# A change to a kernel

A Trainium2 kernel in raw Bass. Each change is traced through the code before it is run; then its result is given, and at the end why.

## The inputs

From the reference program:

~~~python
kernel_name = 'mk_seq_postln_d2_jaxref_r8_107ed4'
~~~

The reference program's inputs, by name, type and shape:

~~~text
L0_attn_x: float32 [16, 256, 128]
L0_attn_W_qkv: float32 [128, 384]
L0_attn_b_qkv: float32 [384]
L0_attn_W_proj: float32 [128, 128]
L0_attn_b_proj: float32 [128]
L0_ffn_q_nw: float32 [255, 128]
L0_ffn_q_nb: float32 [255]
L0_ffn_q_w1: float32 [256, 128, 16]
L0_ffn_q_b1: float32 [256, 16]
L0_ffn_q_w2: float32 [256, 16, 128]
L0_ffn_q_b2: float32 [256, 128]
L0_ffn_k_nw: float32 [255, 128]
L0_ffn_k_nb: float32 [255]
L0_ffn_k_w1: float32 [256, 128, 16]
L0_ffn_k_b1: float32 [256, 16]
L0_ffn_k_w2: float32 [256, 16, 128]
L0_ffn_k_b2: float32 [256, 128]
L0_ffn_v_nw: float32 [255, 128]
L0_ffn_v_nb: float32 [255]
L0_ffn_v_w1: float32 [256, 128, 16]
L0_ffn_v_b1: float32 [256, 16]
L0_ffn_v_w2: float32 [256, 16, 128]
L0_ffn_v_b2: float32 [256, 128]
L0_ffn_f_nw: float32 [255, 128]
L0_ffn_f_nb: float32 [255]
L0_ffn_f_w1: float32 [256, 128, 16]
L0_ffn_f_b1: float32 [256, 16]
L0_ffn_f_w2: float32 [256, 16, 128]
L0_ffn_f_b2: float32 [256, 128]
L1_attn_Wg: float32 [128, 128]
L1_attn_bg: float32 [128]
L1_attn_Wv: float32 [128, 128]
L1_attn_bv: float32 [128]
L1_attn_Wd: float32 [128, 128]
L1_attn_bd: float32 [128]
L1_ffn_Wqkv: float32 [6, 128, 3072]
L1_ffn_q_scale: float32 [6, 64]
L1_ffn_k_scale: float32 [6, 64]
L1_ffn_Wo: float32 [6, 1024, 128]
L1_ffn_ln_g: float32 [6, 128]
L1_ffn_ln_b: float32 [6, 128]
L1_ffn_W1: float32 [6, 128, 682]
L1_ffn_b1: float32 [6, 682]
L1_ffn_W2: float32 [6, 341, 128]
L1_ffn_b2: float32 [6, 128]
~~~

## The kernel

This version passes the check below. Parts that the changes do not touch are left out, as marked.

~~~python
from contextlib import ExitStack
import numpy as np
import concourse.bass as bass
from concourse import mybir
F32 = mybir.dt.float32
BF16 = mybir.dt.bfloat16
F32R = mybir.dt.float32r
U32 = mybir.dt.uint32
I32 = mybir.dt.int32
ALU = mybir.AluOpType
ACT = mybir.ActivationFunctionType
AX_X = mybir.AxisListType.X
SEQS = 16
T = 256
D = 128
PAD = 34
STRIDE = PAD + T
# ... lines 18 to 21 left out
        def _(pool):
            for semaphore in semaphores[0::4]:
                pool.sem_clear(semaphore)
        @block.vector
        def _(dve):
            for semaphore in semaphores[1::4]:
                dve.sem_clear(semaphore)
        @block.scalar
        def _(act):
            for semaphore in semaphores[2::4]:
                act.sem_clear(semaphore)
        @block.sync
        def _(sp):
            for semaphore in semaphores[3::4]:
                sp.sem_clear(semaphore)
A_HEADS = 16
A_DH = D // A_HEADS
A_G = 4
A_GP = 8
# ... lines 41 to 46 left out
def causal_attention(nc, dram, X, rows_dram, ident):
    with ExitStack() as ctx:
        def sb(name, shape, dt=F32):
            return ctx.enter_context(nc.sbuf_tensor("a_" + name, shape, dt))
# ... lines 51 to 62 left out
        mean_w = sb("mean_w", [128, 128])
        eps = sb("eps", [128, 1])
# ... lines 65 to 81 left out
        xc = sb("xc", [128, T])
        xsq = sb("xsq", [128, T])
        std = sb("std", [128, 2])
        rstd = sb("rstd", [128, 2])
        zeros = sb("zeros", [128, 16 * ROW])
        banks = [ctx.enter_context(nc.psum_tensor(f"a_bank{i}", [128, 512], F32)) for i in range(8)]
# ... lines 88 to 92 left out
        def wait(eng, name, seq, per=1, part=None):
# ... lines 94 to 96 left out
        block = ctx.enter_context(nc.Block())
# ... lines 98 to 250 left out
            def mean(t):
                if not live(t):
                    return
                wait(pe, "r_ready", t)
                nc.tensor.matmul(banks[7][:, 0:T], mean_w[:], r[:], start=True, stop=True).then_inc(s["mean_done"], 1)
# ... lines 256 to 262 left out
            def spread(t):
                if not live(t):
                    return
                wait(pe, "rstd_ready", t)
                for half in range(2):
                    mm = nc.tensor.matmul(banks[7][:, 128 * half:128 * half + 128], rstd[:, half:half + 1].to_broadcast([128, 128]), ident[:],
                                          start=True, stop=True)
                mm.then_inc(s["spread_done"], 1)
# ... lines 271 to 302 left out
        def _(act):
            act.wait_ge(s["bias_done"], 1)
            act.wait_ge(s["memset_done"], 5)
            def first_piece(k, job):
# ... lines 307 to 310 left out
                for g in range(2):
                    G = 2 * (job % 4) + g
# ... lines 313 to 396 left out
                nc.gpsimd.tensor_tensor(xsq[:], xc[:], xc[:], ALU.mult).then_inc(s["xsq_ready"], 1)
# ... lines 398 to 401 left out
                    pool.sem_inc(s["gate"], 1)
# ... lines 403 to 408 left out
        def _(dve):
# ... lines 410 to 413 left out
            def rest_of(k, job):
# ... lines 415 to 421 left out
                for g in range(2):
                    G = 2 * (job % 4) + g
# ... lines 424 to 484 left out
            def residual(t):
                if not live(t):
                    return
                wait(dve, "out_done", t)
                wait(dve, "mean_done", t - 1)
                nc.vector.scalar_tensor_tensor(r[:], banks[7][:, 0:T], p_bias[:, 0:1], X[:, t, PAD:], ALU.add, ALU.add)\
                    .then_inc(s["r_ready"], 1)
# ... lines 492 to 496 left out
                nc.vector.tensor_tensor(xc[:], r[:], banks[7][:, 0:T], ALU.subtract).then_inc(s["xc_ready"], 1)
# ... lines 498 to 507 left out
                nc.vector.tensor_tensor(X[:, t, PAD:], xc[:], banks[7][:, 0:T], ALU.mult).then_inc(s["x_ready"], 1)
# ... lines 509 to 540 left out
    bias = np.zeros((2, A_GP, 2, 8, A_DH), np.float32)
    bias[..., :n, :] = b[0:2]
    bias = bias.reshape(2, A_GP, 2, 64)
# ... lines 544 to 558 left out
        for block, piece in enumerate(pieces):
# ... lines 560 to 565 left out
LEAVES = 2 ** DEPTH
# ... lines 567 to 569 left out
CHUNKS = 32
CHUNK_LEAVES = LEAVES // CHUNKS
SLOTS = 64
SG = 4
SGROUPS = SLOTS // SG
NT = SEQS * T // 128
PIECES = 3
BROWS = CHUNK_LEAVES * (PIECES + 1)
ROW = D + BROWS // 2
SRING = 2
UNROLL = 4
PARTS = 4
WIDE = 2 * SG
BATCH = 2
NB = SEQS // BATCH
BT = BATCH * T
BTILES = BT // 128
def standardise(nc, dram, X, XN, ident):
    with ExitStack() as ctx:
        def sb(name, shape, dt=F32):
            return ctx.enter_context(nc.sbuf_tensor("n_" + name, shape, dt))
        mean_w = sb("mean_w", [128, 128])
        var_w = sb("var_w", [128, 1])
        eps = sb("eps", [128, 1])
        xc = sb("xc", [128, 4, BT])
        xsq = sb("xsq", [128, 3, BT])
# ... lines 596 to 598 left out
        ps = ctx.enter_context(nc.psum_tensor("n_ps", [128, 2, 512], F32))
        ps_var = ctx.enter_context(nc.psum_tensor("n_var", [128, 2, 512], F32))
# ... lines 601 to 604 left out
        block = ctx.enter_context(nc.Block())
        @block.tensor
        def _(pe):
            pe.wait_ge(s["memset_done"], 3)
            def mean(b):
                if b >= 2:
                    pe.wait_ge(s["xc_ready"], b - 1)
                nc.tensor.matmul(ps[:, b % 2, :], mean_w[:], X[:, BATCH * b:BATCH * b + BATCH, PAD:], start=True, stop=True)\
                    .then_inc(s["mean_done"], 1)
            def var(b):
                pe.wait_ge(s["xsq_ready"], b + 1)
                if b >= 2:
                    pe.wait_ge(s["sd_ready"], b - 1)
                for t in range(BTILES):
                    mm = nc.tensor.matmul(ps_var[:, b % 2, t:t + 1], xsq[:, b % 3, 128 * t:128 * t + 128], var_w[:],
                                          start=True, stop=True)
                mm.then_inc(s["var_done"], 1)
            def spread(b):
                pe.wait_ge(s["inv_ready"], b + 1)
                if b >= 2:
                    pe.wait_ge(s["xn_ready"], b - 1)
                for t in range(BTILES):
                    mm = nc.tensor.matmul(ps_inv[:, b % 2, 128 * t:128 * t + 128], inv[:, b % 2, t:t + 1].to_broadcast([128, 128]),
                                          ident[:], start=True, stop=True)
                mm.then_inc(s["spread_done"], 1)
# ... lines 630 to 655 left out
                nc.gpsimd.tensor_tensor(xsq[:, b % 3, :], xc[:, b % 4, :], xc[:, b % 4, :], ALU.mult).then_inc(s["xsq_ready"], 1)
        @block.vector
        def _(dve):
            def centre(b):
                dve.wait_ge(s["mean_done"], b + 1)
                if b >= 4:
                    dve.wait_ge(s["xn_ready"], b - 3)
                nc.vector.tensor_tensor(xc[:, b % 4, :].rearrange("p (s t) -> p s t", t=T), X[:, BATCH * b:BATCH * b + BATCH, PAD:],
                                        ps[:, b % 2, :].rearrange("p (s t) -> p s t", t=T), ALU.subtract).then_inc(s["xc_ready"], 1)
# ... lines 665 to 669 left out
            def scaled(b):
                dve.wait_ge(s["spread_done"], b + 1)
                nc.vector.tensor_tensor(XN[:, BT * b:BT * b + BT], xc[:, b % 4, :], ps_inv[:, b % 2, :], ALU.mult).then_inc(s["xn_ready"], 1)
# ... lines 673 to 679 left out
def routed_feed_forwards(nc, dram, src, modules, act_func, rows_dram, out_dram, scattered, gathered, bias_dram, table, pos, ident):
    with ExitStack() as ctx:
        n_mod = len(modules)
        tag = modules[0][0]
        def sb(name, shape, dt=F32):
            return ctx.enter_context(nc.sbuf_tensor(f"{tag}_{name}", shape, dt))
# ... lines 686 to 740 left out
        py = ctx.enter_context(nc.psum_tensor(f"{tag}_ps_y", [128, 512], F32))
# ... lines 742 to 747 left out
        block = ctx.enter_context(nc.Block())
# ... lines 749 to 829 left out
        def _(pe):
# ... lines 831 to 862 left out
            def counts(m, h):
# ... lines 864 to 875 left out
                part = oc_sets[:, m % 2, 16 * h:16 * h + 16, :].rearrange("p c t -> p (c t)")
# ... lines 877 to 957 left out
        def _(act):
# ... lines 959 to 981 left out
            def turned(q, u):
                act.wait_ge(s["xt_done"], q + 1)
                if not isinstance(q, int) or q >= 2:
                    act.wait_ge(s["hid_done"], q - 1)
                nc.scalar.activation(xT[:, u % 2, :], px[:], ACT.Copy).then_inc(s["xt_ready"], 1)
                if not isinstance(q, int) or q >= 4:
                    act.wait_ge(s["out_done"], q - 3)
                nc.scalar.activation(ohT[:, u, :], pl[0:BROWS, :], ACT.Copy).then_inc(s["oh_ready"], 1)
# ... lines 990 to 1070 left out
        def _(dve):
# ... lines 1072 to 1079 left out
            def places(m, h):
# ... lines 1081 to 1083 left out
                part = place[:, half, :].rearrange("p c t -> p (c t)")
# ... lines 1085 to 1135 left out
            def slot_weights(m, q, u):
# ... lines 1137 to 1141 left out
                for j in range(SG):
                    nc.vector.tensor_copy(W1[:, u % 2, j, :], table[:, bass.ds(field(packed, j), 1), 0:128].rearrange("p o n -> p (o n)"))\
                        .then_inc(s["w1_ready"], 1)
                    leaf = (packed >> 6 * j) & (CHUNKS - 1)
# ... lines 1146 to 1195 left out
def gather_rows(nc, target, source, pos, m, arrived):
    for t in range(NT):
        nc.gpsimd.indirect_dma_start(target[:, t, :], None, source, bass.IndirectOffsetOnAxis(ap=pos[:, m, t:t + 1], axis=0))\
            .then_inc(arrived[t // (NT // PARTS)], 16)
def leaf_attention(nc, XN, Q, K, V, v_dram, pos, v_arrived, ident):
    with ExitStack() as ctx:
        def sb(name, shape, dt=F32):
            return ctx.enter_context(nc.sbuf_tensor("t_" + name, shape, dt))
# ... lines 1204 to 1219 left out
        block = ctx.enter_context(nc.Block())
        @block.gpsimd
        def _(pool):
            gather_rows(nc, V, v_dram, pos, 2, v_arrived)
            for part in range(PARTS):
                pool.wait_ge(v_arrived[part], 16 * NT // PARTS)
        @block.tensor
        def _(pe):
            def turned(k):
                if k >= 2:
                    pe.wait_ge(s["qk_ready"], k - 1)
                for n, rows in enumerate((Q, K)):
                    for t in range(2):
                        at = 256 * n + 128 * t
                        mm = nc.tensor.transpose(ps_qk[:, k % 2, at:at + 128], rows[:, 2 * k + t, :], ident[:])
                mm.then_inc(s["tq_done"], 1)
# ... lines 1236 to 1271 left out
        def _(act):
            def turned(k):
                act.wait_ge(s["tq_done"], k + 1)
                if k >= 2:
                    act.wait_ge(s["s_done"], k - 1)
                nc.scalar.activation(QK[:, k % 2, :], ps_qk[:, k % 2, :], ACT.Copy).then_inc(s["qk_ready"], 1)
# ... lines 1278 to 1297 left out
        def _(dve):
            def maxima(k):
# ... lines 1300 to 1305 left out
                nc.vector.tensor_scalar(nm[:, k % 2], mx[:, k % 2], -scale, None, ALU.mult).then_inc(s["nm_ready"], 1)
            def normalised(k):
                dve.wait_ge(s["p_ready"], 2 * k + 2)
                nc.vector.reciprocal(rden[:, k % 2], den[:, k % 2]).then_inc(s["rden_ready"], 1)
# ... lines 1310 to 1312 left out
                for t in range(2):
                    nc.vector.tensor_scalar(Pn[:, k % 2, t, :], P[:, k % 2, t, :], rden[:, k % 2, t:t + 1], None, ALU.mult)\
                        .then_inc(s["pn_ready"], 1)
            def residual(k):
                dve.wait_ge(s["o_done"], k + 1)
                part = XN[:, k * T:(k + 1) * T]
                nc.vector.tensor_tensor(part, part, ps_o[:, k % 2, 0:T], ALU.add).then_inc(s["y_ready"], 1)
            for i in range(SEQS + 3):
                if 1 <= i < SEQS + 1:
                    maxima(i - 1)
                if 1 <= i < SEQS + 1:
# ... lines 1324 to 1330 stand in the diff
        mean_w = sb("mean_w", [128, 128])
        eps = sb("eps", [128, 1])
        r = sb("r", [128, 3, BT])
        xc = sb("xc", [128, 4, BT])
        xsq = sb("xsq", [128, 3, BT])
        std = sb("std", [128, 2, BTILES])
        rstd = sb("rstd", [128, 2, BTILES])
# ... lines 1338 to 1349 stand in the diff
        def flat(t):
# ... lines 1351 to 1371 stand in the diff
                    pe.wait_ge(s["xc_ready"], b - 1)
                nc.tensor.matmul(ps[:, b % 2, :], mean_w[:], r[:, b % 3, :], start=True, stop=True).then_inc(s["mean_done"], 1)
            def var(b):
                pe.wait_ge(s["xsq_ready"], b + 1)
                if b >= 2:
                    pe.wait_ge(s["std_ready"], b - 1)
                for t in range(BTILES):
                    mm = nc.tensor.matmul(ps_var[:, b % 2, t:t + 1], xsq[:, b % 3, 128 * t:128 * t + 128], mean_w[:, 0:1],
                                          start=True, stop=True)
                mm.then_inc(s["var_done"], 1)
            def spread(b):
                pe.wait_ge(s["rstd_ready"], b + 1)
                if b >= 2:
                    pe.wait_ge(s["x_ready"], b - 1)
                for t in range(BTILES):
                    mm = nc.tensor.matmul(ps_rstd[:, b % 2, 128 * t:128 * t + 128], rstd[:, b % 2, t:t + 1].to_broadcast([128, 128]),
# ... lines 1388 to 1395 stand in the diff
                    var(i - 3)
                if i >= 4:
                    spread(i - 4)
        @block.scalar
        def _(act):
            act.wait_ge(s["memset_done"], 2)
            def squared(b):
                act.wait_ge(s["xc_ready"], b + 1)
                if b >= 3:
                    act.wait_ge(s["var_done"], b - 2)
                nc.scalar.activation(xsq[:, b % 3, :], xc[:, b % 4, :], ACT.Square).then_inc(s["xsq_ready"], 1)
            def deviation(b):
                act.wait_ge(s["var_done"], b + 1)
                if b >= 2:
                    act.wait_ge(s["rstd_ready"], b - 1)
                nc.scalar.activation(std[:, b % 2, :], ps_var[:, b % 2, 0:BTILES], ACT.Sqrt, bias=eps[:, 0:1]).then_inc(s["std_ready"], 1)
            for i in range(NB + 2):
                if i < NB:
                    squared(i)
                if i >= 2:
                    deviation(i - 2)
        @block.gpsimd
# ... lines 1418 to 1446 stand in the diff
                if b >= 4:
                    dve.wait_ge(s["x_ready"], b - 3)
                nc.vector.tensor_tensor(xc[:, b % 4, :], r[:, b % 3, :], ps[:, b % 2, :], ALU.subtract).then_inc(s["xc_ready"], 1)
            def inverse(b):
                dve.wait_ge(s["std_ready"], b + 1)
                if b >= 2:
                    dve.wait_ge(s["spread_done"], b - 1)
                nc.vector.reciprocal(rstd[:, b % 2, :], std[:, b % 2, :]).then_inc(s["rstd_ready"], 1)
# ... lines 1455 to 1475 stand in the diff
        half = CHUNKS // 2
        K = table[:, 0:half, :].rearrange("p c (a d) -> p (c a) d", d=D)
        V = table[:, half:CHUNKS, :].rearrange("p c (a d) -> p (c a) d", d=D)
        standardise(nc, dram, X, XN, ident)
        routed_feed_forwards(nc, dram, XN, [("q", Q, 1), ("k", K, 0), ("v", V, 1)], ACT.Relu, rows_dram, out_dram,
# ... lines 1481 to 1487 stand in the diff
        a = lambda n: np.asarray(i[f"L0_ffn_{m}_{n}"])
        nw = np.zeros((LEAVES, D), np.float32)
        nw[:LEAVES - 1] = a("nw")
        nb = np.zeros(LEAVES, np.float32)
# ... lines 1492 to 1494 left out
        w = np.zeros((CHUNKS, D, 2, 128), np.float32)
        w[:, :, 0] = a("w1").reshape(CHUNKS, CHUNK_LEAVES, D, LW).transpose(0, 2, 1, 3).reshape(CHUNKS, D, 128)
        w[:, :, 1] = a("w2").reshape(CHUNKS, 128, D)
        out[m + "_w"] = w.reshape(CHUNKS, D, 256).transpose(1, 0, 2)
        b = np.zeros((CHUNKS, CHUNK_LEAVES, 2, 128), np.float32)
        for leaf in range(CHUNK_LEAVES):
# ... lines 1501 to 1504 left out
def constants_b():
    paths = np.zeros((LEAVES, LEAVES), np.float32)
    for leaf in range(LEAVES):
# ... lines 1508 to 1513 left out
    leaf = np.arange(LEAVES)
    sel = np.concatenate([leaf[:, None] // CHUNK_LEAVES == np.arange(CHUNKS),
                          leaf[:, None] % CHUNK_LEAVES == np.arange(BROWS) % CHUNK_LEAVES], 1)
# ... lines 1517 to 1519 left out
    return {"paths": b(paths.reshape(2, 128, LEAVES).transpose(1, 0, 2)),
            "not_rights": 1.0 - rights.reshape(2, 128).T,
            "leaf_sel": b(sel.astype(np.float32).reshape(2, 128, CHUNKS + BROWS).transpose(1, 0, 2)),
            "later_rows": b(-np.tril(np.ones((128, 128), np.float32))),
            "slot_no": b(np.arange(SLOTS, dtype=np.float32)[None, :]),
            "slot_power": np.float32(64.0) ** (np.arange(SLOTS, dtype=np.float32) % SG)[None, :],
# ... lines 1526 to 1552 stand in the diff
        block = ctx.enter_context(nc.Block())
        def pair(b):
# ... lines 1555 to 1572 stand in the diff
                    pe.wait_ge(s["xc_ready"], b)
                nc.tensor.matmul(ps_mean[:], mean_w[:], r[:, b % 2, :], start=True, stop=True).then_inc(s["mean_done"], 1)
            def var(b):
                pe.wait_ge(s["xsq_ready"], b + 1)
# ... lines 1577 to 1583 stand in the diff
                if b >= 1:
                    pe.wait_ge(s["x_ready"], b)
                for t in range(BTILES):
# ... lines 1587 to 1604 stand in the diff
                    act.wait_ge(s["u_ready"], b - 1)
# ... lines 1606 to 1650 stand in the diff
                    dve.wait_ge(s["r_ready"], b)
# ... lines 1652 to 1657 stand in the diff
                    dve.wait_ge(s["xc_ready"], b - 1)
                nc.vector.tensor_tensor(flat(r[:, b % 2, :]), pair(b), flat(h[:]), ALU.add).then_inc(s["r_ready"], 1)
# ... lines 1660 to 1669 stand in the diff
                    dve.wait_ge(s["spread_done"], b - 1)
# ... lines 1671 to 1686 stand in the diff
LAYERS = 6
TILES = LAYERS * SEQS * 2
HEADS = 16
DH = 64
# ... lines 1691 to 1695 left out
HROWS = [128, 128, HID - 256]
HEAD_COLS = HP * DH
CHUNK_OF = {"q1": 0, "k0": 1, "q0": 2, "k1": 3, "v0": 4, "v1": 5}
W_CHUNKS = len(CHUNK_OF)
# ... lines 1700 to 1709 stand in the diff
        Wo = sb("d_Wo", [128, HP, 128])
        W1a = sb("d_W1a", [128, HID])
        W1g = sb("d_W1g", [128, HID])
        W2 = sb("d_W2", [128, HCH, 128])
# ... lines 1714 to 1721 left out
        ident = sb("d_ident", [128, 128])
        centre = sb("d_centre", [128, 128])
        eps = sb("d_eps", [128, 1])
# ... lines 1725 to 1750 left out
        xsq = sb("d_xsq", [128, 128])
        xsq_sum = sb("d_xsq_sum", [128, 1])
        std = sb("d_std", [128, 1])
# ... lines 1754 to 1756 left out
        G = sb("d_G", [128, HCH, 128])
        H = sb("d_H", [128, HCH, 128])
        pair = [ctx.enter_context(nc.psum_tensor(f"d_pair{i}", [128, 2, 512], F32)) for i in range(4)]
# ... lines 1760 to 1772 left out
        def wait(eng, name, t, ahead=0, per=1, part=None):
# ... lines 1774 to 1776 left out
            eng.wait_ge(s[name], tile * per + (per if part is None else part) + (X_READY_AHEAD if name == "x_ready" else 0))
# ... lines 1778 to 1851 left out
        def heads(flat):
            return flat.rearrange("p (h d) -> p h d", d=DH)
        def flat_pair(ps):
            return ps[:].rearrange("p a n -> p (a n)")
# ... lines 1856 to 1861 stand in the diff
            sp.dma_start(mask_rows[:], dram["window_rows"]).then_inc(s["consts_in"], 16)
            sp.dma_start(centre[:], dram["centre"]).then_inc(s["consts_in"], 16)
# ... lines 1864 to 1873 stand in the diff
            def spread(t):
                if not t.live:
                    return
                wait(sp, "v0_ready", t)
                sp.sem_inc(s["gate_sp"], 1)
                wait(sp, "v1_ready", t)
                sp.sem_inc(s["gate_sp"], 1)
                wait(sp, "pv_done", t, -2)
                sp.sem_inc(s["gate_sp"], 1)
# ... lines 1883 to 2082 left out
                nc.tensor.matmul(centred_bank[:, 0:128], xs2[:], centre[:], start=True, stop=True).then_inc(s["mean_done"], 1)
# ... lines 2084 to 2149 left out
        def _(act):
            act.wait_ge(s["memset_done"], 5)
            def squares(t, half, qk, j):
                if not t.live:
                    return
                ps = (q_pair, k_pair)[half]
# ... lines 2156 to 2238 left out
            def gate(t):
# ... lines 2240 to 2246 left out
                for c in range(HCH):
                    r = HROWS[c]
                    nc.scalar.activation(G[0:r, c, :], gate_bank[0:r, 128 * c:128 * c + 128], ACT.Gelu,
                                         bias=vecs_g[0:r, c:c + 1]).then_inc(s["g_ready"], 1)
# ... lines 2251 to 2346 left out
        def _(dve):
            dve.sem_inc(s["x_ready"], X_READY_AHEAD)
# ... lines 2349 to 2374 left out
            def rotated(t, half, qk, j):
                if not t.live:
                    return
                ps = (q_pair, k_pair)[half]
# ... lines 2379 to 2448 left out
            def gated(t):
# ... lines 2450 to 2487 left out
def constants():
# ... lines 2489 to 2513 left out
    centre = np.eye(128, dtype=np.float32) - np.float32(1.0 / 128)
# ... lines 2515 to 2535 left out
def build(nc, dram, out):
    with ExitStack() as ctx:
        X = ctx.enter_context(nc.sbuf_tensor("X", [128, SEQS, STRIDE], F32))
        ident = ctx.enter_context(nc.sbuf_tensor("ident", [128, 128], F32))
        C_W = ctx.enter_context(nc.sbuf_tensor("c_W", [128, 3, 128], F32))
        C_bias = ctx.enter_context(nc.sbuf_tensor("c_bias", [128, 3], F32))
        s_in = ctx.enter_context(nc.semaphore("x_in"))
        s_const = ctx.enter_context(nc.semaphore("const_in"))
        s_out = ctx.enter_context(nc.semaphore("x_out"))
        with nc.Block() as block:
            @block.sync
            def _(sp):
                sp.dma_start(X[:, :, PAD:], dram["x"].rearrange("d (b t) -> d b t", t=T)).then_inc(s_in, 16)
                sp.dma_start(ident[:], dram["ident"]).then_inc(s_const, 16)
                sp.dma_start(C_W[:], dram["C_W"]).then_inc(s_const, 16)
                sp.dma_start(C_bias[:], dram["C_bias"]).then_inc(s_const, 16)
                sp.wait_ge(s_in, 16)
                sp.wait_ge(s_const, 48)
        rows_dram = [nc.dram_tensor(f"leaf_rows{n}", (SLOTS * 128, ROW), F32).ap() for n in range(3)]
        out_dram = [nc.dram_tensor(f"leaf_out{n}", (SLOTS * 128, D), F32).ap() for n in range(3)]
        scattered = [ctx.enter_context(nc.semaphore(f"leaf_scattered_{name}")) for name in "qkvf"]
        gathered = [ctx.enter_context(nc.semaphore(f"leaf_gathered_{name}")) for name in "qk"]
# ... lines 2558 to 2572 stand in the diff
    nc = _bacc.Bacc("TRN2", target_bir_lowering=False, num_devices=1)
    arrays = {"x": np.asarray(inputs["L0_attn_x"]).reshape(SEQS * T, D).T}
    for part in (constants(), constants_a(), constants_b(), layouts_a(inputs), layouts_b(inputs), layouts_c(inputs),
                 layouts_d(inputs)):
        arrays.update(part)
    dram = {}
    for name, a in arrays.items():
        arrays[name] = a = np.ascontiguousarray(a)
        dram[name] = nc.dram_tensor(name + "_dram", a.shape, mybir.dt.from_np(a.dtype), kind="ExternalInput").ap()
    out = nc.dram_tensor("out_dram", (D, SEQS * T), F32, kind="ExternalOutput").ap()
    build(nc, dram, out)
    r = _run(nc, [{name + "_dram": a for name, a in arrays.items()}], core_ids=[0])
    return np.ascontiguousarray(r.results[0]["out_dram"].T).reshape(SEQS, T, D)
~~~

## The check

Each version is built for the chip and then run in the instruction-level simulator with its race detector on. The run must end, and the outputs must be finite and agree with the reference within bounds. A version can fail by a data race, a semaphore race, a deadlock, NaN or inf, wrong values, a read of memory that it has not written, or a refusal by the build. The simulator fills memory that was never written with NaN and refuses most reads of bytes that still belong to an earlier tile.

## Change 1, to the kernel above

~~~diff
--- before.py
+++ after.py
@@ -1324,7 +1324,7 @@
                     normalised(i - 1)
                 if i >= 3:
                     residual(i - 3)
-def add_and_norm(nc, dram, X, Y, tag, ident, leaf=None, out=None, s_out=None):
+def add_and_norm(nc, dram, X, Y, tag, ident, out, s_out):
     with ExitStack() as ctx:
         def sb(name, shape, dt=F32):
             return ctx.enter_context(nc.sbuf_tensor(f"{tag}_{name}", shape, dt))
@@ -1338,12 +1338,9 @@
         ps = ctx.enter_context(nc.psum_tensor(f"{tag}_ps", [128, 2, 512], F32))
         ps_var = ctx.enter_context(nc.psum_tensor(f"{tag}_var", [128, 2, 512], F32))
         ps_rstd = ctx.enter_context(nc.psum_tensor(f"{tag}_spread", [128, 2, 512], F32))
-        names = "memset_done turned presum r_ready mean_done xc_ready xsq_ready var_done std_ready rstd_ready spread_done x_ready".split()
+        names = "memset_done r_ready mean_done xc_ready xsq_ready var_done std_ready rstd_ready spread_done x_ready".split()
         s = {n: ctx.enter_context(nc.semaphore(f"{tag}_{n}")) for n in names}
         ctx.callback(clear_semaphores, nc, s)
-        if leaf is not None:
-            F, f_dram, pos, f_arrived = leaf
-            ps_f = ctx.enter_context(nc.psum_tensor(f"{tag}_f", [128, 2, 512], F32))
         block = ctx.enter_context(nc.Block())
         def pair(b):
             return X[:, BATCH * b:BATCH * b + BATCH, PAD:]
@@ -1351,21 +1348,13 @@
             return t.rearrange("p (s t) -> p s t", t=T)
         @block.sync
         def _(sp):
-            if out is not None:
-                for b in range(NB):
-                    sp.wait_ge(s["x_ready"], b + 1)
-                    sp.dma_start(out.rearrange("d (b t) -> d b t", t=T)[:, BATCH * b:BATCH * b + BATCH, :], pair(b)).then_inc(s_out, 16)
-                sp.wait_ge(s_out, 16 * NB)
+            for b in range(NB):
+                sp.wait_ge(s["x_ready"], b + 1)
+                sp.dma_start(out.rearrange("d (b t) -> d b t", t=T)[:, BATCH * b:BATCH * b + BATCH, :], pair(b)).then_inc(s_out, 16)
+            sp.wait_ge(s_out, 16 * NB)
         @block.tensor
         def _(pe):
             pe.wait_ge(s["memset_done"], 2)
-            def turned(b):
-                pe.wait_ge(f_arrived[b * PARTS // NB], 16 * NT // PARTS)
-                if b >= 2:
-                    pe.wait_ge(s["r_ready"], b - 1)
-                for t in range(BTILES):
-                    mm = nc.tensor.transpose(ps_f[:, b % 2, 128 * t:128 * t + 128], F[:, BTILES * b + t, :], ident[:])
-                mm.then_inc(s["turned"], 1)
             def mean(b):
                 pe.wait_ge(s["r_ready"], b + 1)
                 if b >= 2:
@@ -1388,8 +1377,6 @@
                                           ident[:], start=True, stop=True)
                 mm.then_inc(s["spread_done"], 1)
             for i in range(NB + 4):
-                if leaf is not None and i < NB:
-                    turned(i)
                 if 1 <= i < NB + 1:
                     mean(i - 1)
                 if 3 <= i < NB + 3:
@@ -1418,29 +1405,14 @@
         def _(pool):
             nc.gpsimd.memset(eps[:], 1e-5).then_inc(s["memset_done"], 1)
             nc.gpsimd.memset(mean_w[:], 1.0 / D).then_inc(s["memset_done"], 1)
-            if leaf is not None:
-                gather_rows(nc, F, f_dram, pos, 0, f_arrived)
-                for part in range(PARTS):
-                    pool.wait_ge(f_arrived[part], 16 * NT // PARTS)
-            else:
-                for b in range(NB):
-                    if b >= 3:
-                        pool.wait_ge(s["mean_done"], b - 2)
-                        pool.wait_ge(s["xc_ready"], b - 2)
-                    nc.gpsimd.tensor_tensor(flat(r[:, b % 3, :]), pair(b), flat(Y[:, BT * b:BT * b + BT]), ALU.add)\
-                        .then_inc(s["r_ready"], 1)
+            for b in range(NB):
+                if b >= 3:
+                    pool.wait_ge(s["mean_done"], b - 2)
+                    pool.wait_ge(s["xc_ready"], b - 2)
+                nc.gpsimd.tensor_tensor(flat(r[:, b % 3, :]), pair(b), flat(Y[:, BT * b:BT * b + BT]), ALU.add)\
+                    .then_inc(s["r_ready"], 1)
         @block.vector
         def _(dve):
-            def presummed(b):
-                part = flat(Y[:, BT * b:BT * b + BT])
-                nc.vector.tensor_tensor(part, part, pair(b), ALU.add).then_inc(s["presum"], 1)
-            def summed(b):
-                dve.wait_ge(s["turned"], b + 1)
-                dve.wait_ge(s["presum"], b + 1)
-                if b >= 3:
-                    dve.wait_ge(s["mean_done"], b - 2)
-                    dve.wait_ge(s["xc_ready"], b - 2)
-                nc.vector.tensor_tensor(r[:, b % 3, :], Y[:, BT * b:BT * b + BT], ps_f[:, b % 2, :], ALU.add).then_inc(s["r_ready"], 1)
             def centre(b):
                 dve.wait_ge(s["mean_done"], b + 1)
                 dve.wait_ge(s["r_ready"], b + 1)
@@ -1455,21 +1427,15 @@
             def scaled(b):
                 dve.wait_ge(s["spread_done"], b + 1)
                 nc.vector.tensor_tensor(pair(b), flat(xc[:, b % 4, :]), flat(ps_rstd[:, b % 2, :]), ALU.mult).then_inc(s["x_ready"], 1)
-            if leaf is not None:
-                for b in range(NB):
-                    presummed(b)
             for i in range(NB + 4):
-                if leaf is not None and i < NB:
-                    summed(i)
                 if 1 <= i < NB + 1:
                     centre(i - 1)
                 if 3 <= i < NB + 3:
                     inverse(i - 3)
                 if i >= 4:
                     scaled(i - 4)
-def fast_feedforward_block(nc, dram, X, rows_dram, out_dram, scattered, gathered, arrived, bias_dram, ident):
+def fast_feedforward_block(nc, dram, X, XN, rows_dram, out_dram, scattered, gathered, arrived, bias_dram, ident, C_W, C_bias):
     with ExitStack() as ctx:
-        XN = ctx.enter_context(nc.sbuf_tensor("b_XN", [128, SEQS * T], F32))
         Q = ctx.enter_context(nc.sbuf_tensor("b_Q", [128, NT, D], F32))[:]
         table = ctx.enter_context(nc.sbuf_tensor("b_table", [128, 2 * CHUNKS, 256], F32))[:]
         pos = ctx.enter_context(nc.sbuf_tensor("b_pos", [128, 3, NT], U32))
@@ -1481,7 +1447,7 @@
                              scattered[0:3], gathered, bias_dram[0:3], table, pos, ident)
         leaf_attention(nc, XN, Q, K, V, out_dram[2], pos, arrived[0], ident)
         routed_feed_forwards(nc, dram, XN, [("f", Q, 1)], ACT.Gelu, rows_dram, out_dram, scattered[3:], gathered, bias_dram[3:], table, pos, ident)
-        add_and_norm(nc, dram, X, XN, "l", ident, leaf=(Q, out_dram[0], pos, arrived[1]))
+        leaf_norm_and_scan(nc, dram, X, XN, Q, out_dram[0], pos, arrived[1], ident, C_W, C_bias)
 def layouts_b(i):
     out = {}
     for m in "qkvf":
@@ -1526,27 +1492,33 @@
             "table_base": np.repeat(np.arange(2, dtype=np.float32)[:, None] * CHUNKS, SLOTS, 1),
             "leaf_mask": b(np.repeat(others[:, None], CHUNKS, 1)),
             "ident": np.eye(128, dtype=np.float32)}
-GATE_BANKS = 5
-def gated_scan(nc, dram, X, X0, W_whole, s_w, ident, W, bias):
+GATE_BANKS = 2
+def leaf_norm_and_scan(nc, dram, X, Y, F, f_dram, pos, f_arrived, ident, W, bias):
     with ExitStack() as ctx:
         def sb(name, shape, dt=F32):
             return ctx.enter_context(nc.sbuf_tensor("c_" + name, shape, dt))
         mean_w = sb("mean_w", [128, 128])
         eps = sb("eps", [128, 1])
+        leaf_r = sb("leaf_r", [128, 2, BT])
+        leaf_xc = sb("leaf_xc", [128, 2, BT])
+        leaf_xsq = sb("leaf_xsq", [128, 2, BT])
+        leaf_std = sb("leaf_std", [128, 2, BTILES])
+        leaf_rstd = sb("leaf_rstd", [128, 2, BTILES])
         gate = sb("gate", [128, 2, 3, BT])
         u = sb("u", [128, BT])
         a = sb("a", [128, BT])
         h = sb("h", [128, BT])
         r = sb("r", [128, 2, BT])
-        xc = sb("xc", [128, 4, BT])
-        xsq = sb("xsq", [128, 3, BT])
+        xc = sb("xc", [128, 2, BT])
+        xsq = sb("xsq", [128, 2, BT])
         std = sb("std", [128, 2, BTILES])
         rstd = sb("rstd", [128, 2, BTILES])
-        ps = ctx.enter_context(nc.psum_tensor("c_gates", [128, GATE_BANKS, 512], F32))
-        ps_mean = ctx.enter_context(nc.psum_tensor("c_mean", [128, 512], F32))
-        ps_var = ctx.enter_context(nc.psum_tensor("c_var", [128, 512], F32))
-        ps_rstd = ctx.enter_context(nc.psum_tensor("c_spread", [128, 512], F32))
-        names = """memset_done gates_done gate_ready u_ready a_ready h_ready r_ready mean_done xc_ready
+        bank = lambda name: ctx.enter_context(nc.psum_tensor("c_" + name, [128, 512], F32))
+        ps_f, ps_leaf_mean, ps_leaf_rstd, ps_var, ps_mean, ps_rstd = (bank(n) for n in ("f", "leaf_mean", "leaf_spread", "var", "mean", "spread"))
+        ps_gates = ctx.enter_context(nc.psum_tensor("c_gates", [128, GATE_BANKS, 512], F32))
+        ps_leaf_var, ps_scan_var = ps_var[:, 0:BTILES], ps_var[:, 8:8 + BTILES]
+        names = """memset_done turned presum leaf_r_ready leaf_mean_done leaf_xc_ready leaf_xsq_ready leaf_var_done leaf_std_ready
+            leaf_rstd_ready leaf_spread_done leaf_x_ready gates_done gate_ready u_ready a_ready h_ready r_ready mean_done xc_ready
             xsq_ready var_done std_ready rstd_ready spread_done x_ready copied gate""".split()
         s = {n: ctx.enter_context(nc.semaphore("c_" + n)) for n in names}
         ctx.callback(clear_semaphores, nc, s)
@@ -1555,18 +1527,44 @@
             return X[:, BATCH * b:BATCH * b + BATCH, PAD:]
         def flat(t):
             return t.rearrange("p (s t) -> p s t", t=T)
-        @block.sync
-        def _(sp):
-            sp.dma_start(W_whole[:], dram["Wqkv"][0]).then_inc(s_w, 16)
         @block.tensor
         def _(pe):
             pe.wait_ge(s["memset_done"], 2)
+            def turned(b):
+                pe.wait_ge(f_arrived[b * PARTS // NB], 16 * NT // PARTS)
+                if b >= 1:
+                    pe.wait_ge(s["leaf_r_ready"], b)
+                for t in range(BTILES):
+                    mm = nc.tensor.transpose(ps_f[:, 128 * t:128 * t + 128], F[:, BTILES * b + t, :], ident[:])
+                mm.then_inc(s["turned"], 1)
+            def leaf_mean(b):
+                pe.wait_ge(s["leaf_r_ready"], b + 1)
+                if b >= 1:
+                    pe.wait_ge(s["leaf_xc_ready"], b)
+                nc.tensor.matmul(ps_leaf_mean[:], mean_w[:], leaf_r[:, b % 2, :], start=True, stop=True).then_inc(s["leaf_mean_done"], 1)
+            def leaf_var(b):
+                pe.wait_ge(s["leaf_xsq_ready"], b + 1)
+                if b >= 1:
+                    pe.wait_ge(s["leaf_std_ready"], b)
+                for t in range(BTILES):
+                    mm = nc.tensor.matmul(ps_leaf_var[:, t:t + 1], leaf_xsq[:, b % 2, 128 * t:128 * t + 128], mean_w[:, 0:1],
+                                          start=True, stop=True)
+                mm.then_inc(s["leaf_var_done"], 1)
+            def leaf_spread(b):
+                pe.wait_ge(s["leaf_rstd_ready"], b + 1)
+                if b >= 1:
+                    pe.wait_ge(s["leaf_x_ready"], b)
+                for t in range(BTILES):
+                    mm = nc.tensor.matmul(ps_leaf_rstd[:, 128 * t:128 * t + 128], leaf_rstd[:, b % 2, t:t + 1].to_broadcast([128, 128]),
+                                          ident[:], start=True, stop=True)
+                mm.then_inc(s["leaf_spread_done"], 1)
             def gates(b):
+                pe.wait_ge(s["leaf_x_ready"], b + 1)
                 for n in range(3):
                     job = 3 * b + n
                     if job >= GATE_BANKS:
                         pe.wait_ge(s["gate_ready"], job - GATE_BANKS + 1)
-                    nc.tensor.matmul(ps[:, job % GATE_BANKS, :], W[:, n, :], pair(b), start=True, stop=True).then_inc(s["gates_done"], 1)
+                    nc.tensor.matmul(ps_gates[:, job % GATE_BANKS, :], W[:, n, :], pair(b), start=True, stop=True).then_inc(s["gates_done"], 1)
             def mean(b):
                 pe.wait_ge(s["r_ready"], b + 1)
                 if b >= 1:
@@ -1577,7 +1575,7 @@
                 if b >= 1:
                     pe.wait_ge(s["std_ready"], b)
                 for t in range(BTILES):
-                    mm = nc.tensor.matmul(ps_var[:, t:t + 1], xsq[:, b % 3, 128 * t:128 * t + 128], mean_w[:, 0:1], start=True, stop=True)
+                    mm = nc.tensor.matmul(ps_scan_var[:, t:t + 1], xsq[:, b % 2, 128 * t:128 * t + 128], mean_w[:, 0:1], start=True, stop=True)
                 mm.then_inc(s["var_done"], 1)
             def spread(b):
                 pe.wait_ge(s["rstd_ready"], b + 1)
@@ -1587,18 +1585,34 @@
                     mm = nc.tensor.matmul(ps_rstd[:, 128 * t:128 * t + 128], rstd[:, b % 2, t:t + 1].to_broadcast([128, 128]), ident[:],
                                           start=True, stop=True)
                 mm.then_inc(s["spread_done"], 1)
-            for i in range(NB + 4):
+            for i in range(NB + 3):
                 if i < NB:
+                    turned(i)
+                    leaf_mean(i)
+                if 3 <= i:
+                    var(i - 3)
+                if i < NB:
+                    leaf_var(i)
+                if 3 <= i:
+                    spread(i - 3)
+                if 2 <= i < NB + 2:
+                    mean(i - 2)
+                if i < NB:
+                    leaf_spread(i)
                     gates(i)
-                if 1 <= i < NB + 1:
-                    mean(i - 1)
-                if 3 <= i < NB + 3:
-                    var(i - 3)
-                if i >= 4:
-                    spread(i - 4)
         @block.scalar
         def _(act):
             act.wait_ge(s["memset_done"], 2)
+            def leaf_squared(b):
+                act.wait_ge(s["leaf_xc_ready"], b + 1)
+                if b >= 2:
+                    act.wait_ge(s["leaf_var_done"], b - 1)
+                nc.scalar.activation(leaf_xsq[:, b % 2, :], leaf_xc[:, b % 2, :], ACT.Square).then_inc(s["leaf_xsq_ready"], 1)
+            def leaf_deviation(b):
+                act.wait_ge(s["leaf_var_done"], b + 1)
+                if b >= 2:
+                    act.wait_ge(s["leaf_rstd_ready"], b - 1)
+                nc.scalar.activation(leaf_std[:, b % 2, :], ps_leaf_var, ACT.Sqrt, bias=eps[:, 0:1]).then_inc(s["leaf_std_ready"], 1)
             def gates(b):
                 if b >= 2:
                     act.wait_ge(s["a_ready"], b - 1)
@@ -1606,45 +1620,77 @@
                 for n in range(3):
                     job = 3 * b + n
                     act.wait_ge(s["gates_done"], job + 1)
-                    nc.scalar.activation(gate[:, b % 2, n, :], ps[:, job % GATE_BANKS, :], (ACT.Sigmoid, ACT.Tanh, ACT.Sigmoid)[n],
+                    nc.scalar.activation(gate[:, b % 2, n, :], ps_gates[:, job % GATE_BANKS, :], (ACT.Sigmoid, ACT.Tanh, ACT.Sigmoid)[n],
                                          bias=bias[:, n:n + 1]).then_inc(s["gate_ready"], 1)
+            def squared(b):
+                act.wait_ge(s["xc_ready"], b + 1)
+                if b >= 2:
+                    act.wait_ge(s["var_done"], b - 1)
+                nc.scalar.activation(xsq[:, b % 2, :], xc[:, b % 2, :], ACT.Square).then_inc(s["xsq_ready"], 1)
             def deviation(b):
                 act.wait_ge(s["var_done"], b + 1)
                 if b >= 2:
                     act.wait_ge(s["rstd_ready"], b - 1)
-                nc.scalar.activation(std[:, b % 2, :], ps_var[:, 0:BTILES], ACT.Sqrt, bias=eps[:, 0:1]).then_inc(s["std_ready"], 1)
+                nc.scalar.activation(std[:, b % 2, :], ps_scan_var, ACT.Sqrt, bias=eps[:, 0:1]).then_inc(s["std_ready"], 1)
             for i in range(NB + 3):
+                if 3 <= i:
+                    squared(i - 3)
+                if 1 <= i < NB + 1:
+                    gates(i - 1)
                 if i < NB:
-                    gates(i)
-                if i >= 3:
+                    leaf_squared(i)
+                if 3 <= i:
                     deviation(i - 3)
+                if i < NB:
+                    leaf_deviation(i)
         @block.gpsimd
         def _(pool):
             nc.gpsimd.memset(eps[:], 1e-5).then_inc(s["memset_done"], 1)
-            nc.gpsimd.memset(mean_w[:], 1.0 / 128).then_inc(s["memset_done"], 1)
-            def squared(b):
-                pool.wait_ge(s["xc_ready"], b + 1)
-                if b >= 3:
-                    pool.wait_ge(s["var_done"], b - 2)
-                nc.gpsimd.tensor_tensor(xsq[:, b % 3, :], xc[:, b % 4, :], xc[:, b % 4, :], ALU.mult).then_inc(s["xsq_ready"], 1)
+            nc.gpsimd.memset(mean_w[:], 1.0 / D).then_inc(s["memset_done"], 1)
+            gather_rows(nc, F, f_dram, pos, 0, f_arrived)
             def copied(b):
                 pool.wait_ge(s["x_ready"], b + 1)
                 pool.wait_ge(s["r_ready"], b + 1)
                 pool.sem_inc(s["gate"], 1)
-                nc.gpsimd.tensor_copy(pair(b), flat(X0[:, BT * b:BT * b + BT])).then_inc(s["copied"], 1)
-            for i in range(NB + 3):
-                if i < NB:
-                    squared(i)
-                if i >= 3:
-                    copied(i - 3)
+                nc.gpsimd.tensor_copy(pair(b), flat(Y[:, BT * b:BT * b + BT])).then_inc(s["copied"], 1)
+            for b in range(NB):
+                copied(b)
+            for part in range(PARTS):
+                pool.wait_ge(f_arrived[part], 16 * NT // PARTS)
         @block.vector
         def _(dve):
-            def scanned(b):
+            def presummed(b):
+                part = flat(Y[:, BT * b:BT * b + BT])
+                nc.vector.tensor_tensor(part, part, pair(b), ALU.add).then_inc(s["presum"], 1)
+            def summed(b):
+                dve.wait_ge(s["turned"], b + 1)
+                dve.wait_ge(s["presum"], b + 1)
+                if b >= 2:
+                    dve.wait_ge(s["leaf_mean_done"], b - 1)
+                    dve.wait_ge(s["leaf_xc_ready"], b - 1)
+                nc.vector.tensor_tensor(leaf_r[:, b % 2, :], Y[:, BT * b:BT * b + BT], ps_f[:], ALU.add).then_inc(s["leaf_r_ready"], 1)
+            def leaf_centre(b):
+                dve.wait_ge(s["leaf_mean_done"], b + 1)
+                dve.wait_ge(s["leaf_r_ready"], b + 1)
+                if b >= 2:
+                    dve.wait_ge(s["leaf_xsq_ready"], b - 1)
+                    dve.wait_ge(s["leaf_x_ready"], b - 1)
+                nc.vector.tensor_tensor(leaf_xc[:, b % 2, :], leaf_r[:, b % 2, :], ps_leaf_mean[:], ALU.subtract).then_inc(s["leaf_xc_ready"], 1)
+            def leaf_inverse(b):
+                dve.wait_ge(s["leaf_std_ready"], b + 1)
+                if b >= 2:
+                    dve.wait_ge(s["leaf_spread_done"], b - 1)
+                nc.vector.reciprocal(leaf_rstd[:, b % 2, :], leaf_std[:, b % 2, :]).then_inc(s["leaf_rstd_ready"], 1)
+            def leaf_scaled(b):
+                dve.wait_ge(s["leaf_spread_done"], b + 1)
+                nc.vector.tensor_tensor(pair(b), flat(leaf_xc[:, b % 2, :]), flat(ps_leaf_rstd[:]), ALU.mult).then_inc(s["leaf_x_ready"], 1)
+            def gated(b):
                 dve.wait_ge(s["gate_ready"], 3 * b + 3)
                 if b >= 1:
                     dve.wait_ge(s["h_ready"], 2 * b)
                 nc.vector.tensor_tensor(u[:], gate[:, b % 2, 0, :], gate[:, b % 2, 1, :], ALU.mult).then_inc(s["u_ready"], 1)
                 nc.vector.tensor_scalar(a[:], gate[:, b % 2, 2, :], 0.998, 0.001, ALU.mult, ALU.add).then_inc(s["a_ready"], 1)
+            def scanned(b):
                 dve.wait_ge(s["u_ready"], b + 1)
                 dve.wait_ge(s["a_ready"], b + 1)
                 if b >= 1:
@@ -1652,6 +1698,7 @@
                 for half in range(2):
                     cols = slice(T * half, T * half + T)
                     nc.vector.tensor_tensor_scan(h[:, cols], a[:, cols], u[:, cols], 0.0, ALU.mult, ALU.add).then_inc(s["h_ready"], 1)
+            def residual(b):
                 dve.wait_ge(s["h_ready"], 2 * b + 2)
                 if b >= 2:
                     dve.wait_ge(s["mean_done"], b - 1)
@@ -1660,10 +1707,10 @@
             def centre(b):
                 dve.wait_ge(s["mean_done"], b + 1)
                 dve.wait_ge(s["r_ready"], b + 1)
-                if b >= 4:
-                    dve.wait_ge(s["x_ready"], b - 3)
-                    dve.wait_ge(s["xsq_ready"], b - 3)
-                nc.vector.tensor_tensor(xc[:, b % 4, :], r[:, b % 2, :], ps_mean[:], ALU.subtract).then_inc(s["xc_ready"], 1)
+                if b >= 2:
+                    dve.wait_ge(s["x_ready"], b - 1)
+                    dve.wait_ge(s["xsq_ready"], b - 1)
+                nc.vector.tensor_tensor(xc[:, b % 2, :], r[:, b % 2, :], ps_mean[:], ALU.subtract).then_inc(s["xc_ready"], 1)
             def inverse(b):
                 dve.wait_ge(s["std_ready"], b + 1)
                 if b >= 2:
@@ -1671,16 +1718,31 @@
                 nc.vector.reciprocal(rstd[:, b % 2, :], std[:, b % 2, :]).then_inc(s["rstd_ready"], 1)
             def scaled(b):
                 dve.wait_ge(s["spread_done"], b + 1)
-                nc.vector.tensor_tensor(X0[:, BT * b:BT * b + BT], xc[:, b % 4, :], ps_rstd[:], ALU.mult).then_inc(s["x_ready"], 1)
-            for i in range(NB + 4):
+                dve.wait_ge(s["leaf_r_ready"], b + 1)
+                nc.vector.tensor_tensor(Y[:, BT * b:BT * b + BT], xc[:, b % 2, :], ps_rstd[:], ALU.mult).then_inc(s["x_ready"], 1)
+            for b in range(NB):
+                presummed(b)
+            for i in range(NB + 3):
                 if i < NB:
-                    scanned(i)
-                if 1 <= i < NB + 1:
-                    centre(i - 1)
-                if 3 <= i < NB + 3:
+                    summed(i)
+                if 2 <= i < NB + 2:
+                    gated(i - 2)
+                if i < NB:
+                    leaf_centre(i)
+                if 2 <= i < NB + 2:
+                    scanned(i - 2)
+                if 3 <= i:
                     inverse(i - 3)
-                if i >= 4:
-                    scaled(i - 4)
+                if 2 <= i < NB + 2:
+                    residual(i - 2)
+                if i < NB:
+                    leaf_inverse(i)
+                if 3 <= i:
+                    scaled(i - 3)
+                if i < NB:
+                    leaf_scaled(i)
+                if 2 <= i < NB + 2:
+                    centre(i - 2)
 def layouts_c(i):
     return {"C_W": np.stack([np.asarray(i["L1_attn_W" + n]).T for n in "gvd"], 1),
             "C_bias": np.stack([np.asarray(i["L1_attn_b" + n]) for n in "gvd"], 1)}
@@ -1700,10 +1762,11 @@
 SPREADS = (6, 8)
 UNROLLED = 4
 X_READY_AHEAD = SEQS * 2
-def local_attention_layers(nc, dram, X, XM, W_whole, s_w):
+def local_attention_layers(nc, dram, X, XM):
     with ExitStack() as ctx:
         def sb(name, shape, dt=F32):
             return ctx.enter_context(nc.sbuf_tensor(name, shape, dt))
+        W_whole = sb("d_W_whole", [128, W_CHUNKS, 512])
         W_high = sb("d_W_high", [128, W_CHUNKS, 512], F32R)
         W_low = sb("d_W_low", [128, W_CHUNKS, 512], F32R)
         W_cut = sb("d_W_cut", [128, 512])
@@ -1856,6 +1919,7 @@
         block = ctx.enter_context(nc.Block())
         @block.sync
         def _(sp):
+            sp.dma_start(W_whole[:], dram["Wqkv"][0]).then_inc(s["w_in"], 16)
             sp.dma_start(ident[:], dram["ident"]).then_inc(s["consts_in"], 16)
             sp.dma_start(rot_const[:], dram["rotary"]).then_inc(s["consts_in"], 16)
             sp.dma_start(mask[:], dram["window_mask"]).then_inc(s["consts_in"], 16)
@@ -1864,10 +1928,7 @@
             def of_layer(name, l):
                 return dram[name][bass.ds(l, 1)]
             def load_projections(l):
-                if isinstance(l, int) and l == 0:
-                    sp.wait_ge(s_w, 16)
-                    sp.sem_inc(s["w_in"], 16)
-                else:
+                if not (isinstance(l, int) and l == 0):
                     sp.dma_start(W_whole[:], of_layer("Wqkv", l).rearrange("o p c n -> p (o c) n")).then_inc(s["w_in"], 16)
                 sp.dma_start(qkscale[:], of_layer("qk_scale", l).rearrange("o a d -> (o a d)").partition_broadcast(128)
                              .rearrange("p (a d) -> p a d", a=2)).then_inc(s["qks_in"], 16)
@@ -2558,15 +2619,12 @@
         arrived = [[ctx.enter_context(nc.semaphore(f"leaf_arrived_{name}{part}")) for part in range(PARTS)] for name in "vf"]
         bias_dram = [nc.dram_tensor(f"leaf_bias_{name}", (CHUNKS, CHUNK_LEAVES * PIECES, 256), BF16).ap() for name in "qkvf"]
         causal_attention(nc, dram, X, rows_dram, ident)
-        fast_feedforward_block(nc, dram, X, rows_dram, out_dram, scattered, gathered, arrived, bias_dram, ident)
         X0 = ctx.enter_context(nc.sbuf_tensor("X0", [128, SEQS * T], F32))
-        W_whole = ctx.enter_context(nc.sbuf_tensor("d_W_whole", [128, W_CHUNKS, 512], F32))
-        s_w = ctx.enter_context(nc.semaphore("w_whole_in"))
-        gated_scan(nc, dram, X, X0, W_whole, s_w, ident, C_W, C_bias)
+        fast_feedforward_block(nc, dram, X, X0, rows_dram, out_dram, scattered, gathered, arrived, bias_dram, ident, C_W, C_bias)
         with ExitStack() as inner:
             XM = inner.enter_context(nc.sbuf_tensor("XM", [128, SEQS, STRIDE], F32))
-            local_attention_layers(nc, dram, X, XM, W_whole, s_w)
-        add_and_norm(nc, dram, X, X0, "o", ident, out=out, s_out=s_out)
+            local_attention_layers(nc, dram, X, XM)
+        add_and_norm(nc, dram, X, X0, "o", ident, out, s_out)
 def kernel(**inputs):
     import concourse.bacc as _bacc
     from concourse.bass_utils import run_bass_kernel_spmd as _run
~~~

### Trace

1. The hunks, in order.
- `add_and_norm`: the `leaf` branch goes; `turned`, `presum` and `ps_f` are removed; `out` becomes mandatory.
- `fast_feedforward_block`: `b_XN` is replaced by a passed `XN` (X0), and `leaf_norm_and_scan` is called last.
- `leaf_norm_and_scan`: new `leaf_*` buffers two deep; `xc` and `xsq` go to two slots; `GATE_BANKS` goes 5 to 2. There are six single banks, and `ps_var` is split into columns 0:4 and 8:12.
- PE, ACT, Pool and DVE programs: leaf work merged with scan work; `squared` moves to ACT; Pool gathers and then copies; `scaled` writes Y.
- Local attention: `W_whole` becomes local, loaded on `w_in`; `s_w` is removed.
- `build`: X0 is allocated earlier and passed as XN.

2. Does the memory fit? PSUM: f, leaf_mean, leaf_spread, var, mean and spread make 6 banks, plus 2 for gates, so 8 of 8. The SBUF visible in the fused block is X 18.1 KiB, X0 16, Q 16, table 64, and about 43 for the new buffers. With the small constants this is about 160 KiB of roughly 208. In local attention X0 and `W_whole` were already live before. It fits.

3. Are the operands legal? `Y + ps_f`, `leaf_r - ps_leaf_mean` and `leaf_xc * ps_leaf_rstd` each have one PSUM input on DVE. Pool touches only SBUF. The PSUM outputs are fp32 and at most 512 columns wide. Nothing here would be refused.

4. Is Y used safely? `presummed(b)` adds X into Y; `summed(b)` waits `presum >= b+1`, then reads it. `scaled(b)` overwrites Y only after `leaf_r_ready >= b+1`. Pool `copied(b)` waits `x_ready >= b+1` and reads it. Y then holds the scan output, which the final `add_and_norm` receives as X0. The values carry through.

5. Is X used safely? `leaf_scaled(b)` writes `pair(b)` after the spread, long after `summed(b)` observed `presum`. PE `gates(b)` waits `leaf_x_ready >= b+1`. The scan residual follows the gates through `gate_ready`, `u_ready` and `h_ready`. `copied(b)` waits `r_ready >= b+1` and `x_ready >= b+1`, both downstream of the gate matmuls and the residual. It closes.

6. Could the merged order deadlock? Trip 0: DVE `summed(0)` meets PE `turned(0)`; then `leaf_mean(0)`, `leaf_centre(0)`, ACT `leaf_squared(0)`, PE `leaf_var(0)`, ACT `leaf_deviation(0)`, DVE `leaf_inverse(0)`, PE `leaf_spread(0)`, DVE `leaf_scaled(0)`, PE `gates(0)`. Gate job 2 needs `gate_ready >= 1`, which ACT gives in its trip 1, where nothing precedes `gates(0)`. DVE reads those gates in its trip 2.

7. A middle trip, i = 4. PE `var(1)` needs `xsq_ready >= 2`, from ACT `squared(1)`, which needs `xc_ready >= 2` from DVE `centre(1)` at the end of trip 3. That needs `mean(1)`, in PE trip 3. ACT `gates(3)` needs PE `gates(3)` from PE trip 3, which needs `leaf_scaled(3)` in DVE trip 3. DVE `inverse(1)` needs ACT `deviation(1)`, behind `leaf_squared(4)`, whose `leaf_centre(4)` comes earlier in the DVE trip. PE `mean(2)` needs `residual(2)`, after `inverse(1)`, which needs only `var(1)`, already issued on PE. No cycle.

8. The last trips. NB = 8, so i reaches 10. At i = 10 only `var(7)`, `spread(7)`, `squared(7)`, `deviation(7)`, `inverse(7)` and `scaled(7)` remain. `mean(7)` and `centre(7)` fell in trip 9. Pool finishes its eight copies and then rechecks the arrivals. The run drains.

9. Are the two-deep slots released? `leaf_r`: `leaf_mean_done >= b-1` and `leaf_xc_ready >= b-1`. `leaf_xc`: `leaf_xsq_ready` and `leaf_x_ready >= b-1`. `leaf_xsq`: `leaf_var_done >= b-1`. `xc`: `x_ready` and `xsq_ready >= b-1`. `xsq`: `var_done >= b-1`. Each wait names batch b-2, the last user of the slot.

10. Next is the shared bank: `ps_leaf_var, ps_scan_var = ps_var[:, 0:BTILES], ps_var[:, 8:8 + BTILES]`. Columns 0:4 and 8:12 do not overlap, but both lie in one 2 KiB bank and in all four quadrants. The Trainium skill's page on PSUM says that two engines on one bank and quadrant at once raise an error even at disjoint columns. The guard must therefore be by bank. The waits present are per half: `var(b)` waits `std_ready >= b`, and `leaf_var(b)` waits `leaf_std_ready >= b`.

11. Can `var(i-2)`, in PE trip i+1, meet ACT `leaf_deviation(i)`? Before it, PE ran `leaf_spread(i)`, which waited `leaf_rstd_ready >= i+1`. DVE `leaf_inverse(i)` had waited `leaf_std_ready >= i+1`. The leaf read is therefore finished. This direction closes for i up to 7.

12. Can `leaf_var(i)` meet ACT `deviation(i-3)`? PE issues `var(i-3)` and then `leaf_var(i)` directly. Take i = 3. `var(0)` brings `var_done` to 1. `leaf_var(3)` waits `leaf_xsq_ready >= 4` and `leaf_std_ready >= 3`. The second is met by `leaf_deviation(2)` in ACT trip 2. The first is met by ACT `leaf_squared(3)`, and the ACT order in trip 3 is `squared(0)`, `gates(2)`, `leaf_squared(3)`, `deviation(0)`, `leaf_deviation(3)`. `deviation(0)` comes after the increment that releases PE.

13. Does anything else order the pair? `std_ready >= 1` is needed on PE only by `var(1)` in trip 4, and through `rstd_ready` by `spread(0)`, issued after `leaf_var(3)`. In the other direction `deviation(0)` waits only `var_done >= 1`, reached before `leaf_var(3)`. Neither access waits for the other.

14. Do they coincide in time? Completion of `leaf_squared(3)` frees PE for four small matmuls into columns 0:4. ACT moves straight on to `deviation(0)`, reading columns 8:12, whose `var_done` was probably met during `gates(2)`. Both start at about the same moment. The same pairing recurs for i = 3 to 7.

15. Would values alone suffer? `start=True` on `leaf_var` clears written bits for the whole bank but leaves the data, and no later matmul accumulates there. In a model without bank conflicts `deviation` would read correct sums. The fault is the access itself.

16. The remaining places. `W_whole` is loaded once with `w_in` += 16, and `load_projections(0)` skips both its load and the former `sem_inc`, so the count stays 16 for layer 0. `add_and_norm` keeps its waits for the non-leaf path. `memset_done` still reaches 2.

17. Weighing: space, legality, slot release, progress and data flow all close. One fault remains: PE `leaf_var(i)` writes the bank from which ACT `deviation(i-3)` reads, unordered, first at i = 3. The forecast is a PSUM bank conflict. The residual doubt is whether disjoint columns in one bank are reported by the check.

Verdict before the run: it fails with a data race (chance of passing: 30 in 100).

### Result

The version failed with a data race.

~~~text
PsumBankConflict: PSUM bank conflict (core 0): PE WRITE(c_var) and the earlier Activation READ(c_var) both use PSUM bank 3, partitions 0-31, and nothing orders them: the earlier instruction is Activation instruction #1138 and engine PE is only synchronized with Activation instructions through #1137.
Prior Instruction I-11428 : ACT Activation wait:S[c_var_done]>=1 out=[dt.float32@c_std_set:[[8, 128], [1, 4]]] in=[dt.float32@c_var_set+8:[[512, 128], [1, 4]], dt.float32@c_eps_set:[[1, 128], [1, 1]], 1, 0] func=ActivationFunctionType.Sqrt  update:S[c_std_ready]++1
Current Instruction I-11146 :  PE Matmult wait:S[c_leaf_std_ready]>=3 out=[dt.float32@c_var_set:[[512, 128], [1, 1]]] in=[dt.float32@c_mean_w_set:[[128, 128], [1, 1]], dt.float32@c_leaf_xsq_set+512:[[1024, 128], [1, 128]]] start_tensor_calc=True stop_tensor_calc=True tile_size=(128, 128) tile_position=(0, 0) 
~~~

## Trying a fix

Steps 10, 12 and 13 found this: the earlier Activation #1138 is `deviation(0)`, reading `c_var` from column 8 once `c_var_done` is 1. The current PE Matmult, with `c_leaf_std_ready` at least 3, is `leaf_var(3)`. PE is synchronized only through Activation #1137. `leaf_var(b)` lacks a wait for `deviation(b - 3)`.

~~~diff
--- before.py
+++ after.py
@@ -1547,4 +1547,6 @@
                 if b >= 1:
                     pe.wait_ge(s["leaf_std_ready"], b)
+                if b >= 3:
+                    pe.wait_ge(s["std_ready"], b - 2)
                 for t in range(BTILES):
                     mm = nc.tensor.matmul(ps_leaf_var[:, t:t + 1], leaf_xsq[:, b % 2, 128 * t:128 * t + 128], mean_w[:, 0:1],
~~~

`deviation(b - 3)` raises `std_ready` to `b - 2`, so the wait ends that bank read before `leaf_var(b)` writes. The new risk is a deadlock: `deviation(b - 3)` needs `var(b - 3)`, issued earlier on PE, and `rstd_ready` from an earlier trip; `leaf_squared(b)` before it needs only `leaf_mean(b)`. No cycle appears. The opposite pairing is closed through `leaf_spread`. A second fault in left-out lines remains possible, but unlikely. Chance of passing: 90 in 100.

The patched version passed the check.

The pass confirms that the added `std_ready` wait satisfies the check and does not deadlock; the patched version was not run on a chip. It cures the fault and gives up only the overlap of `leaf_var(b)` with `deviation(b - 3)`. The forecast's "needs only `leaf_mean(b)`" is false: `leaf_squared(b)` waits on `leaf_xc_ready` and, from b = 2, `leaf_var_done`, and `squared(b - 3)` and `gates(b - 1)` precede it. None of these needs `leaf_var(b)`.

## Why change 1 failed

The deciding rule, in the message and the Trainium skill's PSUM page, is that two engines must be ordered per bank and quadrant, even at disjoint columns. Before the change the scan had `c_var` to itself, and the wait of `var(b)` on `std_ready >= b` protected it. A chip would be harmed if the accesses overlap: the page reports a collision error and wrong read data.

The trace in hindsight. The forecast before the run of change 1 was right, by the real cause. Steps 12 and 13 decided it.

Step 7 is false in "which needs only `var(1)`": `inverse(1)` also depends on PE `leaf_mean(4)`, through `leaf_centre(4)`, `leaf_squared(4)` and the ACT order before `deviation(1)`. That matmul is issued earlier too, so no cycle follows.

Step 14's timing was a guess that the finding did not need. The result settles step 17's doubt: disjoint columns of one bank are reported. The opposite direction, which step 11 closes, needed no new wait: the patched version passed without one.

To carry over. When a change packs two statistics into column ranges of one PSUM bank, check every access to one range against every access that another engine makes to the other, in both directions. Look for an order between the two, by a wait on the earlier access or through a chain of waits that includes its completion. A wait that reaches only an instruction before that access on the same engine is not enough.
